# A change to a kernel

A Trainium2 kernel in raw Bass. Each change is traced through the code before it is run; then its result is given, and at the end why.

## The inputs

The reference program's inputs, by name, type and shape:

~~~text
x: float32 [8, 256, 512]
ctx_512: float32 [8, 256, 128]
L0_attn_W_qkv: float32 [512, 4096]
L0_attn_W_z: float32 [512, 2048]
L0_attn_W_b: float32 [512, 16]
L0_attn_W_a: float32 [512, 16]
L0_attn_conv_w: float32 [4096, 4]
L0_attn_dt_bias: float32 [16]
L0_attn_A_log: float32 [16]
L0_attn_norm_weight: float32 [128]
L0_attn_W_out: float32 [2048, 512]
L0_xattn_Wc: float32 [512, 512]
L0_xattn_bc: float32 [512]
L0_ffn_w_gate: float32 [2048, 512]
L0_ffn_w_up: float32 [2048, 512]
L0_ffn_w_down: float32 [512, 2048]
~~~

## The kernel

This version passes the check below. Parts that the changes do not touch are left out, as marked.

~~~python
from contextlib import ExitStack
import concourse.bass as bass
from concourse import mybir
F32 = mybir.dt.float32
F32R = mybir.dt.float32r
F16 = mybir.dt.float16
BF16 = mybir.dt.bfloat16
F8 = mybir.dt.float8e4
I32 = mybir.dt.int32
ALU = mybir.AluOpType
ACT = mybir.ActivationFunctionType
AX_X = mybir.AxisListType.X
P = 128
B, T, D = 8, 256, 512
KT = D // P
TT = B * T // P
HK, HV, DK = 8, 16, 128
PAIRS = B // 2
STEPS = HK * PAIRS
# ... lines 20 to 25 stand in the diff
def bcast(ap, dim, n):
    u = ap.unsqueeze(dim)
    shape = list(u.shape)
    shape[dim] = n
    return u.to_broadcast(shape)
def clear_semaphores(nc, first, last):
# ... lines 32 to 37 left out
def prepare(nc, ctx, ident, neg_half, x, W_b, W_a, conv_w, dt_bias, A_log, norm_weight):
    sh = Shared()
    def keep(name, shape, dt):
        return ctx.enter_context(nc.sbuf_tensor(name, shape, dt))
    sh.ident, sh.neg_half = ident, neg_half
    sh.ident16 = keep("ident16", [P, P], F16)
    sh.ones = keep("ones", [P, P], F32)
    sh.mask_ge = keep("mask_ge", [P, P], F32)
    sh.mask_gt = keep("mask_gt", [P, P], F32)
# ... lines 47 to 53 stand in the diff
    sh.norm_half = keep("norm_half", [P, 1], F32)
    sh.gates = keep("gates", [P, 2 * (STEPS + 1), 16], F32)
    with ExitStack() as st:
        def sb(name, shape, dt):
            return st.enter_context(nc.sbuf_tensor(name, shape, dt))
        def ps(name, shape, dt):
            return st.enter_context(nc.psum_tensor(name, shape, dt))
        def sem(name):
            return st.enter_context(nc.semaphore(name))
# ... lines 63 to 75 left out
        blocks = sb("blocks", [P, LEVELS + 2, P], F16)
# ... lines 77 to 94 left out
        x_in, small_in = [sem(f"x_in{k}") for k in range(2)], sem("small_in")
        const, consts_done = sem("const"), sem("consts_done")
        stat, ln_var, rstd_done, xn_done = sem("stat"), sem("ln_var"), sem("rstd_done"), sem("xn_done")
        transposed, xt_done, hi_done, lo_done = sem("transposed"), sem("xt_done"), sem("hi_done"), sem("lo_done")
        ba_ps, ba_done, ba_turned = sem("ba_ps"), sem("ba_done"), sem("ba_turned")
        gate_act, gate_dve, cum_ps = sem("gate_act"), sem("gate_dve"), sem("cum_ps")
        R = TT // 2
        BEFORE = 2
        with nc.Block() as block:
# ... lines 104 to 121 left out
            def _(pool):
# ... lines 123 to 127 left out
                def low_part(i, odd):
                    for k in range(2):
                        pool.wait_ge(hi_done, 2 * i + k + 1)
                        tok = bass.ds((2 * i + k) * P, P)
                        pool.tensor_tensor(sh.xn_lo[:, :, tok], xn_t[:, odd, k, :].rearrange("p (k t) -> p k t", k=KT),
                                           sh.xn_hi[:, :, tok].bitcast(F32), ALU.subtract).then_inc(lo_done, 1)
                pool.memset(sh.ones[:, :], 1.0).then_inc(const, 1)
                pool.memset(sh.neg_half[:, :], -0.5).then_inc(const, 1)
                pool.wait_ge(const, 2)
                pool.affine_select(out=sh.mask_ge[:, :], in_=sh.ones[:, :], compare_op=ALU.is_ge, fill=0.0, base=0,
                                   pattern=[[1, P]], channel_multiplier=-1).then_inc(const, 1)
                pool.wait_ge(const, 3)
                pool.affine_select(out=sh.ident[:, :], in_=sh.mask_ge[:, :], compare_op=ALU.is_ge, fill=0.0, base=0,
                                   pattern=[[-1, P]], channel_multiplier=1).then_inc(consts_done, 1)
                pool.sem_inc(lo_done, BEFORE)
# ... lines 143 to 150 left out
                pool.affine_select(out=sh.mask_gt[:, :], in_=sh.ones[:, :], compare_op=ALU.is_gt, fill=0.0, base=0,
                                   pattern=[[1, P]], channel_multiplier=-1).then_inc(const, 1)
                pool.affine_select(out=sh.mask_lt[:, :], in_=sh.ones[:, :], compare_op=ALU.is_gt, fill=0.0, base=0,
                                   pattern=[[-1, P]], channel_multiplier=1).then_inc(consts_done, 1)
                pool.memset(blocks[:, :, :], 1.0).then_inc(const, 1)
                pool.wait_ge(const, 5)
                for l in range(LEVELS + 1):
                    m = 2 ** l
                    v = blocks[:, l, :].rearrange("p (c w) -> p c w", w=m)
                    pool.affine_select(out=v, in_=v, compare_op=ALU.is_ge, fill=0.0, base=0,
                                       pattern=[[-m, P // m], [0, m]], channel_multiplier=1).then_inc(const, 1)
                pool.wait_ge(const, 5 + LEVELS + 1)
                for l in range(LEVELS + 1):
                    m = 2 ** l
                    v = blocks[:, l, :].rearrange("p (c w) -> p c w", w=m)
                    pool.affine_select(out=v, in_=v, compare_op=ALU.is_ge, fill=0.0, base=m - 1,
# ... lines 167 to 176 stand in the diff
                    for k in range(2):
                        dve.wait_ge(x_in[k], 16 * (i + 1))
                        dve.bn_stats(stats[:, k, :], x_sb[:, bass.ds(2 * i + k, 1), :].rearrange("p a d -> p (a d)"))
                    dve.drain()
                    for k in range(2):
                        dve.bn_aggr(moments[:, odd, k, :], stats[:, k, :]).then_inc(stat, 1)
                    for k in range(2):
# ... lines 184 to 186 left out
                        dve.tensor_scalar(var_eps[:, odd, k:k + 1], moments[:, odd, k, 1:2], LN_EPS, None,
                                          ALU.add).then_inc(ln_var, 1)
                def normalise(i, odd):
                    for k in range(2):
# ... lines 191 to 193 left out
                        dve.tensor_scalar(xn[:, k, :], x_sb[:, bass.ds(2 * i + k, 1), :].rearrange("p a d -> p (a d)"),
                                          moments[:, odd, k, 0:1], rstd[:, odd, k:k + 1],
                                          ALU.subtract, ALU.mult).then_inc(xn_done, 1)
# ... lines 197 to 220 left out
                dve.tensor_tensor(y[:, :, :], ps_ba[:, :, HV:], bcast(bias_row[:, :], 1, TT), ALU.add).then_inc(gate_dve, 1)
                dve.wait_ge(gate_act, 3)
                dve.tensor_scalar(beta[:, :, :], beta[:, :, :], 0.5, 0.5, ALU.mult, ALU.add).then_inc(gate_dve, 1)
                dve.tensor_scalar(u[:, :, :], ya[:, :, :], 1.0, None, ALU.add).then_inc(gate_dve, 1)
                dve.wait_ge(gate_dve, 3)
                dve.tensor_scalar(um1[:, :, :], u[:, :, :], -1.0, None, ALU.add).then_inc(gate_dve, 1)
# ... lines 227 to 229 left out
                dve.tensor_tensor(um1[:, :, :], um1[:, :, :], is0[:, :, :], ALU.add).then_inc(gate_dve, 1)
# ... lines 231 to 236 left out
                dve.tensor_tensor(ln_u[:, :, :], ln_u[:, :, :], is0[:, :, :], ALU.add).then_inc(gate_dve, 1)
# ... lines 238 to 240 left out
                dve.scalar_tensor_tensor(out=y[:, :, :], in0=y[:, :, :], scalar=0.0, in1=ln_u[:, :, :],
                                         op0=ALU.max, op1=ALU.add).then_inc(gate_dve, 1)
                dve.wait_ge(gate_dve, 11)
                dve.tensor_tensor(g[:, :, :], y[:, :, :], bcast(e_alog[:, :], 1, TT), ALU.mult).then_inc(gate_dve, 1)
# ... lines 245 to 249 left out
                dve.tensor_tensor(g_lo[:, :, :], g[:, :, :], g_hi[:, :, :].bitcast(F32), ALU.subtract).then_inc(gate_dve, 1)
# ... lines 251 to 260 left out
            def _(pe):
                def transposes(i):
                    for k in range(2):
# ... lines 264 to 266 left out
                        for c in range(KT):
                            last = pe.transpose(ps_t[k][:, c * P:(c + 1) * P], xn[:, k, c * P:(c + 1) * P], sh.ident[:, :])
# ... lines 269 to 276 left out
                pe.sem_inc(ba_ps, BEFORE)
# ... lines 278 to 288 left out
                for t in range(TT):
                    last = pe.transpose(ps_ba[:, t, :], ba_t[:, t, :], sh.ident[0:2 * HV, 0:2 * HV])
# ... lines 291 to 297 left out
            def _(act):
                def copy_turned(i, odd):
                    for k in range(2):
# ... lines 301 to 303 left out
                        act.activation(xn_t[:, odd, k, :], ps_t[k][:, :], ACT.Copy).then_inc(xt_done, 1)
                def copy_gates(i, odd):
                    act.wait_ge(ba_ps, i + 1 + BEFORE)
                    act.activation(ba_t[:, bass.ds(2 * i, 2), :], ps_bat[odd][:, :, :], ACT.Copy).then_inc(ba_done, 1)
                act.sem_inc(ba_done, BEFORE)
# ... lines 309 to 330 left out
def delta_rule(nc, sh, W_qkv, W_z, out_t):
    with ExitStack() as st:
        def sb(name, shape, dt):
            return st.enter_context(nc.sbuf_tensor(name, shape, dt))
        def sem(name):
            return st.enter_context(nc.semaphore(name))
# ... lines 337 to 341 left out
        S = range(2)
# ... lines 343 to 366 left out
        decay = [sb(f"decay{s}", [P, 4, P], F32) for s in S]
        kk_diag = [sb(f"kk_diag{s}", [P, 2, P], F32) for s in S]
        qk_diag = [sb(f"qk_diag{s}", [P, 2, P], F32) for s in S]
        kk_off = [sb(f"kk_off{s}", [P, P], F32) for s in S]
        qk_off = [sb(f"qk_off{s}", [P, P], F32) for s in S]
# ... lines 372 to 382 stand in the diff
        v = [sb(f"v{s}", [P, 4, P], F32) for s in S]
        w = [sb(f"w{s}", [P, 4, P], F32) for s in S]
        o = [sb(f"o{s}", [P, 4, P], F32) for s in S]
        w_decayed, o_off = kk_diag, qk_diag
        o_out = [sb(f"o_out{s}", [P, 2, T], F32) for s in S]
# ... lines 388 to 392 left out
        bank_a = [st.enter_context(nc.psum_tensor(f"bank_a{s}", [P, 4, P], F32)) for s in S]
        bank_b = [st.enter_context(nc.psum_tensor(f"bank_b{s}", [P, 4, P], F32)) for s in S]
        bank_c = [st.enter_context(nc.psum_tensor(f"bank_c{s}", [P, 4, P], F32)) for s in S]
        w_in = [sem(f"w_in{i}") for i in range(RAW)]
        w_hi_done, w_lo_done = sem("w_hi_done"), sem("w_lo_done")
        proj_ps = sem("proj_ps")
        proj_ev = sem("proj_ev")
        conv = sem("conv")
        th_done, silu_done = sem("th_done"), sem("silu_done")
        sq_done, ss_ps, ss_done, rn_done = sem("sq_done"), sem("ss_ps"), sem("ss_done"), sem("rn_done")
        r_split, diag_done, rk_ps, k_done = sem("r_split"), sem("diag_done"), sem("rk_ps"), sem("k_done")
        z_th_done, z_mul, z_done = sem("z_th_done"), sem("z_mul"), sem("z_done")
# ... lines 405 to 413 stand in the diff
        w_ps, w0_done, aw_ps, res_done, w_done = two("w_ps"), two("w0_done"), two("aw_ps"), two("res_done"), two("w_done")
        wd_done, yz_ps, v2_done, vr_done, off_done = (two("wd_done"), two("yz_ps"), two("v2_done"), two("vr_done"),
                                                      two("off_done"))
        o_ps, o0_done, o1_done, oss_done, ovar = two("o_ps"), two("o0_done"), two("o1_done"), two("oss_done"), two("ovar")
        opow, oscale, on_done, ot_ps, out_done, out_dma = (two("opow"), two("oscale"), two("on_done"), two("ot_ps"),
                                                           two("out_done"), two("out_dma"))
        with nc.Block() as zero:
            @zero.sync
            def _(sp):
# ... lines 423 to 425 left out
                for s in S:
                    sp.sem_inc(out_dma[s], 16 * FIRST)
            @zero.tensor
            def _(pe):
                pe.sem_inc(rk_ps, FIRST)
            @zero.scalar
            def _(act):
                for s in S:
                    act.sem_inc(o0_done[s], FIRST)
            @zero.gpsimd
            def _(pool):
                pool.memset(qkv[:, :, :], 0.0)
                pool.memset(z_silu[:, :, :], 0.0)
                pool.memset(k_unit[:, :], 0.0)
# ... lines 440 to 445 stand in the diff
            def _(dve):
                dve.memset(conv_in[:, :, :, :], 0.0)
                for z in (z_raw, z_th):
                    dve.memset(z[:, :, :], 0.0)
                dve.memset(q_scale[:, :, :], 0.0)
                for done in (conv, k_done, *o1_done, *res_done):
                    dve.sem_inc(done, FIRST)
        with nc.Block() as block:
# ... lines 454 to 484 left out
            def _(pe):
                def project(n, g, p, first, last):
                    tok = bass.ds(N2 * p, N2)
                    for part in range(first, last):
                        j, k = part // KT, part % KT
                        if k == 0:
# ... lines 491 to 493 left out
                            elif j < 4:
# ... lines 495 to 497 left out
                        cols = slice(P * j, P * j + P)
# ... lines 499 to 513 left out
                def scores(n):
                    pe.wait_ge(k_done, n + FIRST)
                    blocks = [(slice(T * s, T * s + P), slice(T * s + P, T * s + T), slice(T * s, T * s + T)) for s in S]
                    for s in S:
                        b0, b1, both = blocks[s]
                        pe.wait_ge(o0_done[s], n + FIRST)
                        pe.matmul(bank_a[s][:, 0:2, :], k_unit[:, b0], k_unit[:, both], start=True, stop=True)
                        pe.matmul(bank_a[s][:, 2, :], k_unit[:, b1], k_unit[:, b1], start=True,
                                  stop=True).then_inc(kk_ps[s], 1)
                    for s in S:
                        b0, b1, both = blocks[s]
                        pe.wait_ge(res_done[s], 2 * n + FIRST)
                        pe.matmul(bank_b[s][:, 0:2, :], k_unit[:, b0], qkv[:, 0, both], start=True, stop=True)
                        pe.matmul(bank_b[s][:, 2, :], k_unit[:, b1], qkv[:, 0, b1], start=True,
                                  stop=True).then_inc(qk_ps[s], 1)
                def values(n):
                    for s in S:
                        pe.wait_ge(kk_off_done[s], n + 1)
                        pe.wait_ge(silu_done, 3 * n + 1)
                        for hb in range(4):
                            k, e = hb // 2, hb % 2
                            at = T * s + P * k
                            last = pe.transpose(bank_a[s][:, hb, :], qkv[:, 2 + e, at:at + P], sh.ident[:, :])
                        last.then_inc(v_ps[s], 1)
                def first_inverse(n):
# ... lines 539 to 554 stand in the diff
                        pe.wait_ge(r_done[s], LEVELS * n + l + 1)
                        if l == 0:
# ... lines 557 to 571 stand in the diff
                    else:
                        pe.wait_ge(vr_done[s], n + 1)
                    for e in range(2):
                        last = pe.matmul(bank_c[s][:, e, :], inv_r[s][:, 2 * k + e, :], v_r[s][:, e, :],
                                         start=True, stop=True)
                    last.then_inc(w_ps[s], 1)
                def residual(n, k, s):
# ... lines 579 to 583 left out
                    for e in range(2):
                        last = pe.matmul(bank_b[s][:, e, :], ia_t[s][:, 2 * k + e, :], w[s][:, 2 * k + e, :],
                                         start=True, stop=True)
                    last.then_inc(aw_ps[s], 1)
                def correct(n, k, s):
                    pe.wait_ge(res_done[s], 2 * n + k + 1 + FIRST)
                    for e in range(2):
                        last = pe.matmul(bank_c[s][:, e, :], inv_r[s][:, 2 * k + e, :], resid[s][:, e, :],
                                         start=True, stop=True)
                    last.then_inc(w_ps[s], 1)
                def between(n, s):
                    pe.wait_ge(wd_done[s], n + 1)
                    pe.matmul(bank_b[s][:, 0:2, :], kk_off[s][:, :], w_decayed[s][:, :, :], start=True, stop=True)
                    pe.matmul(bank_b[s][:, 2:4, :], qk_off[s][:, :], w_decayed[s][:, :, :], start=True,
                              stop=True).then_inc(yz_ps[s], 1)
                def outputs(n, k, s):
                    pe.wait_ge(w_done[s], 2 * n + k + 1)
                    bank = bank_c[s] if k else bank_a[s]
                    for e in range(2):
                        last = pe.matmul(bank[:, e, :], attn_t[s][:, 2 * k + e, :], w[s][:, 2 * k + e, :],
# ... lines 604 to 617 left out
                def to_channels(n, projects):
                    for s in S:
# ... lines 620 to 622 left out
                        for e in range(2):
                            for k in range(2):
                                last = pe.transpose(proj[s][:, (2 * e + k) * P:(2 * e + k + 1) * P], o[s][:, 2 * k + e, :],
                                                    sh.ident[:, :])
                        last.then_inc(ot_ps[s], 1)
                def step(n, g, p):
# ... lines 629 to 638 left out
                    for l in range(LEVELS):
# ... lines 640 to 680 left out
            def _(act):
                def tile_copy(n, j):
                    act.wait_ge(proj_ps, TILES * n + j + 1)
                    src = proj[j % 2][:, :]
                    if j < 4:
                        by_batch = src.rearrange("p (b t) -> p b t", b=2)
                        act.wait_ge(conv, CONVS * n + FIRST)
                        act.activation(conv_in[:, j, :, TAPS - 1:], by_batch, ACT.Copy)
                        act.wait_ge(*((qk_ps[1], n + 1) if j < 2 else (v_ps[1], n + 1)))
                        act.activation(qkv[:, j, :].rearrange("p (b t) -> p b t", b=2), by_batch, ACT.Copy,
                                       scale=taps[:, j, TAPS - 1:]).then_inc(proj_ev, 1)
                    else:
                        act.wait_ge(z_done, n + 1 + FIRST)
                        act.activation(z_raw[:, j - 4, :], src, ACT.Copy).then_inc(proj_ev, 1)
                def split(g, j):
                    act.wait_ge(w_in[j % RAW], 16 * (TILES // RAW * g + j // RAW + 1))
                    act.activation(w_hi[:, :, P * j:P * j + P], w_raw[j % RAW][:, :, :], ACT.Copy).then_inc(w_hi_done, 1)
                def squares(n):
                    for s in S:
# ... lines 700 to 706 stand in the diff
                    for s in S:
                        act.wait_ge(d_ps[s], n + 1)
                        act.activation(decay[s][:, :, :], proj[s][:, :].rearrange("p (h t) -> p h t", h=4),
                                       ACT.Exp).then_inc(decay_done[s], 1)
                    squares(n)
# ... lines 712 to 714 left out
                    for s in S:
                        act.wait_ge(kk_done[s], n + 1)
                        act.activation(kk_off[s][:, :], bank_a[s][:, 1, :], ACT.Copy).then_inc(kk_off_done[s], 1)
                    for s in S:
                        act.wait_ge(qk_done[s], n + 1)
                        act.activation(qk_off[s][:, :], bank_b[s][:, 1, :], ACT.Copy).then_inc(qk_off_done[s], 1)
                    if project:
# ... lines 722 to 746 stand in the diff
                            if l == 3:
                                act.wait_ge(conv, CONVS * n + CONVS // 2 + FIRST)
                                act.wait_ge(silu_done, 3 * n + 1)
                                act.activation(th[:, :, :], qkv[:, 0:2, :], ACT.Tanh).then_inc(th_done, 1)
                            if next_g is not None and l in (0, 1, 5):
                                split(next_g, l if l < 2 else 2)
                    def w_copy(k):
                        for s in S:
                            act.wait_ge(w_ps[s], 4 * n + 2 * k + 1)
                            act.activation(w[s][:, 2 * k:2 * k + 2, :], bank_c[s][:, 0:2, :],
                                           ACT.Copy).then_inc(w0_done[s], 1)
                    w_copy(0)
                    if project:
                        act.wait_ge(silu_done, 3 * n + 3)
                        act.activation(th[:, :, :], qkv[:, 0:2, :], ACT.Square).then_inc(sq_done, 1)
# ... lines 762 to 764 left out
                    for s in S:
                        act.wait_ge(v2_done[s], n + 1)
                        act.activation(v_r[s][:, :, :], v[s][:, 2:4, :], ACT.Copy).then_inc(vr_done[s], 1)
                    for s in S:
                        for e in range(2):
                            last = act.activation(o_off[s][:, e, :], bank_b[s][:, 2 + e, :], ACT.Copy,
# ... lines 771 to 777 left out
                    for s in S:
                        act.wait_ge(o_ps[s], 2 * n + 1)
                        act.activation(o[s][:, 0:2, :], bank_a[s][:, 0:2, :], ACT.Copy).then_inc(o0_done[s], 1)
# ... lines 781 to 792 left out
            def _(dve):
                def tap(n, j, k):
# ... lines 795 to 800 left out
                    dve.scalar_tensor_tensor(out=out, in0=conv_in[:, j, :, k:k + T], scalar=taps[:, j, k:k + 1], in1=out,
                                             op0=ALU.mult, op1=ALU.add).then_inc(conv, 1)
                def silu(n, i):
                    tiles, places = (slice(2, 4), slice(0, 2)) if i == 0 else (slice(i - 1, i), slice(i - 1, i))
                    dve.wait_ge(th_done, 2 * n + (1 if i == 0 else 2))
                    dve.scalar_tensor_tensor(out=qkv[:, tiles, :], in0=th[:, places, :], scalar=1.0, in1=qkv[:, tiles, :],
                                             op0=ALU.add, op1=ALU.mult).then_inc(silu_done, 1)
                def split(j, count):
                    dve.wait_ge(w_hi_done, count)
                    cols = slice(P * j, P * j + P)
                    dve.tensor_tensor(w_lo[:, :, cols], w_raw[j % RAW][:, :, :], w_hi[:, :, cols].bitcast(F32),
                                      ALU.subtract).then_inc(w_lo_done, 1)
# ... lines 813 to 817 left out
                def variances(n):
                    for s in S:
                        dve.wait_ge(oss_done[s], n + 1)
                        dve.wait_ge(gate_done, 4 * n + 1)
                        dve.tensor_tensor(o_var[s][:, :].rearrange("p (k e) -> p k e", k=2),
                                          o_ss[s][:, :].rearrange("p (k e) -> p k e", k=2),
                                          bcast(q_last[:, 1, 2 * s:2 * s + 2], 2, 2), ALU.mult).then_inc(ovar[s], 1)
                    for s in S:
                        dve.wait_ge(ovar[s], 2 * n + 1)
                        dve.tensor_scalar(o_var[s][:, :], o_var[s][:, :], 1.0 / DK, EPS, ALU.mult, ALU.add).then_inc(ovar[s], 1)
# ... lines 828 to 846 left out
                def step(n, project, next_g):
                    for s in S:
                        dve.wait_ge(kk_ps[s], n + 1)
                        dve.tensor_tensor(kk_diag[s][:, :, :], bank_a[s][:, 0:3:2, :], bcast(sh.mask_gt[:, :], 1, 2),
                                          ALU.mult).then_inc(kk_done[s], 1)
                        dve.wait_ge(decay_done[s], n + 1)
                        dve.wait_ge(kk_done[s], n + 1)
                        dve.wait_ge(ia_done[s], n + FIRST)
                        for hb in range(4):
                            last = dve.scalar_tensor_tensor(out=a_t[s][:, hb, :], in0=decay[s][:, hb, :],
                                                            scalar=gate[:, s, hb:hb + 1], in1=kk_diag[s][:, hb // 2, :],
# ... lines 858 to 865 stand in the diff
                    variances(n)
                    for s in S:
                        dve.wait_ge(qk_ps[s], n + 1)
                        dve.tensor_tensor(qk_diag[s][:, :, :], bank_b[s][:, 0:3:2, :], bcast(sh.mask_ge[:, :], 1, 2),
                                          ALU.mult).then_inc(qk_done[s], 1)
                    silu(n, 0)
                    def attention(s):
                        dve.wait_ge(qk_done[s], n + 1)
                        for hb in range(4):
                            dve.scalar_tensor_tensor(out=attn_t[s][:, hb, :], in0=decay[s][:, hb, :],
                                                     scalar=gate[:, s, hb:hb + 1], in1=qk_diag[s][:, hb // 2, :],
                                                     op0=ALU.mult, op1=ALU.mult)
                    if project:
                        tap(n, 0, 0)
# ... lines 880 to 887 stand in the diff
                            attention(0)
                        if project:
                            if l in (1, 2):
                                tap(n, 1, l - 1)
                                tap(n, 0, l)
# ... lines 893 to 899 left out
                    def take_residual(k):
                        for s in S:
                            dve.wait_ge(aw_ps[s], 2 * n + k + 1)
                            dve.tensor_tensor(resid[s][:, 0:2, :], v[s][:, 2 * k:2 * k + 2, :], bank_b[s][:, 0:2, :],
                                              ALU.subtract).then_inc(res_done[s], 1)
                    def add_correction(k, s):
                        dve.wait_ge(w_ps[s], 4 * n + 2 * k + 2)
                        wk = w[s][:, 2 * k:2 * k + 2, :]
                        dve.tensor_tensor(wk, wk, bank_c[s][:, 0:2, :], ALU.add).then_inc(w_done[s], 1)
# ... lines 909 to 924 left out
                    if project:
                        dve.wait_ge(ss_ps, n + 1)
                        dve.tensor_scalar(sumsq[:, :], proj[0][:, 0:8], EPS, None, ALU.add).then_inc(ss_done, 1)
                    v_tap(2, 2)
                    for s in S:
                        dve.wait_ge(yz_ps[s], n + 1)
                        for e in range(2):
                            last = dve.scalar_tensor_tensor(out=v[s][:, 2 + e, :], in0=bank_b[s][:, e, :],
                                                            scalar=gate[:, s, 4 + e:5 + e], in1=v[s][:, 2 + e, :],
                                                            op0=ALU.mult, op1=ALU.add)
# ... lines 935 to 949 left out
                    for s in S:
                        dve.wait_ge(o_ps[s], 2 * n + 2)
                        dve.wait_ge(off_done[s], n + 1)
                        dve.tensor_tensor(o[s][:, 2:4, :], bank_c[s][:, 0:2, :], o_off[s][:, :, :],
                                          ALU.subtract).then_inc(o1_done[s], 1)
# ... lines 955 to 974 left out
            def _(pool):
                def normalise(n):
# ... lines 977 to 979 left out
                    for s in S:
                        pool.wait_ge(opow[s], n + 1)
                        pool.tensor_tensor(o_scale[s][:, :].rearrange("p (k e) -> p k e", k=2),
                                           o_pow[s][:, :].rearrange("p (k e) -> p k e", k=2),
                                           bcast(q_last[:, 0, 2 * s:2 * s + 2], 2, 2), ALU.mult).then_inc(oscale[s], 1)
                    for s in S:
                        pool.wait_ge(oscale[s], n + 1)
                        pool.tensor_tensor(o[s][:, :, :], o[s][:, :, :], bcast(o_scale[s][:, :], 2, P),
# ... lines 988 to 994 left out
                def step(n, project):
                    normalise(n)
                    for s in S:
                        pool.wait_ge(a_done[s], n + 1)
                        pool.tensor_tensor(ia_t[s][:, :, :], a_t[s][:, :, :], bcast(sh.ident[:, :], 1, 4),
                                           ALU.add).then_inc(ia_done[s], 1)
# ... lines 1001 to 1003 left out
                    pool.tensor_tensor(z_silu[:, :, :], z_th[:, :, :], z_raw[:, :, :], ALU.add).then_inc(z_done, 1)
                    if project:
# ... lines 1006 to 1015 left out
                        pool.tensor_tensor(r_lo[:, :], r_norm[:, 4:8], r_hi[:, :].bitcast(F32), ALU.subtract).then_inc(r_split, 1)
# ... lines 1017 to 1028 left out
def attend(nc, ident, neg_half, x, ctx_in, out_t, W_out, Wc, bc, w_gate, w_up, w_down, x2_dram, xq_dram, wq_dram):
    HEADS, GROUPS, HD = 16, 4, 32
# ... lines 1031 to 1041 left out
    with ExitStack() as st:
        def sb(name, shape, dt):
            return st.enter_context(nc.sbuf_tensor(name, shape, dt))
        def sem(name):
            return st.enter_context(nc.semaphore(name))
        def two(name):
            return [sem(f"{name}{u}") for u in U]
# ... lines 1049 to 1102 left out
        wo_in = [sem(f"wo_in{i}") for i in range(4)]
        wo_hi_done, wo_lo_done = sem("wo_hi_done"), sem("wo_lo_done")
        wc_in, wc_ps, wc_t_done, wc_hi_done, wc_done = (sem("wc_in"), sem("wc_ps"), sem("wc_t_done"), sem("wc_hi_done"),
                                                        sem("wc_done"))
        k_zero, ctx_k_in, ctx_v_in, rep_done, k_ps, k_done = (sem("k_zero"), sem("ctx_k_in"), sem("ctx_v_in"),
                                                              sem("rep_done"), sem("k_ps"), sem("k_done"))
        o_in, o_hi_done, o_lo_done, o_used = two("o_in"), two("o_hi_done"), two("o_lo_done"), sem("o_used")
# ... lines 1110 to 1121 left out
        wq_in, wq_dma = [sem(f"wq_in{i}") for i in range(RAW)], two("wq_dma")
        wq_blocks, wq_scaled, wq_steps, wq_round, wq_done = (sem("wq_blocks"), sem("wq_scaled"), sem("wq_steps"),
                                                             sem("wq_round"), sem("wq_done"))
# ... lines 1125 to 1129 left out
        with nc.Block() as block:
            @block.sync
            def _(sp):
# ... lines 1133 to 1150 left out
                def load_chunk(b, i):
# ... lines 1152 to 1154 left out
                    if i < 4:
                        rows = (w_gate, w_up)[i // 2].rearrange("(n p) d -> n p d", p=P)
# ... lines 1157 to 1250 left out
            def _(pe):
# ... lines 1252 to 1275 left out
                def keys(b, half):
# ... lines 1277 to 1281 left out
                    for i in range(2):
                        for k in range(2):
                            rows = k_rep[:, k, 2 * half + i, :, :].rearrange("p j d -> p (j d)")
# ... lines 1285 to 1383 left out
            def _(act):
                def split(b, u, e):
                    act.wait_ge(o_in[e], 16 * (2 * b + u + 1))
                    act.wait_ge(*((y_ps[1 - u], b + u) if e else (o_used, 2 * b + u)))
                    act.activation(o_hi[e][:, :, :], o_raw[e][:, :, :], ACT.Copy).then_inc(o_hi_done[e], 1)
# ... lines 1389 to 1395 left out
                def queries(b, u):
                    act.wait_ge(t_ps[u], b + 1)
                    act.wait_ge(s_ps[u], GROUPS * b)
                    act.activation(q_t[u][:, :, :], ps_t[:, :].rearrange("p (k t) -> p k t", k=KT),
                                   ACT.Copy).then_inc(q_done[u], 1)
                def keys(b, half):
# ... lines 1402 to 1404 left out
                    for j in range(PER):
                        rows = slice(HD * j, HD * j + HD)
# ... lines 1407 to 1421 left out
                def turned(b, c, u):
                    act.wait_ge(pt_ps[u], GROUPS * b + c + 1)
                    act.wait_ge(pv_ps[u], GROUPS * b + c)
                    act.activation(probs_t[u][:, 0, :, :].rearrange("p j s -> p (j s)"), ps_s[u][0][:, :],
                                   ACT.Copy).then_inc(pt0_done[u], 1)
                def mixed(b, u):
                    act.wait_ge(pv_ps[u], GROUPS * (b + 1))
                    act.wait_ge(c_ps[u], b)
                    act.activation(mix_hi[u][:, :, :], ps_v[u][:, :, :], ACT.Copy).then_inc(mhi_done[u], 1)
# ... lines 1431 to 1458 left out
                for i in range(WP):
                    act.wait_ge(wo_in[i % 4], 16 * (i // 4 + 1))
                    act.activation(wo_hi[:, 2 * i:2 * i + 2, :], wo_raw[i % 4], ACT.Copy).then_inc(wo_hi_done, 1)
# ... lines 1462 to 1466 left out
                for o in range(KT):
# ... lines 1468 to 1472 left out
                    act.activation(turned_rows, ps_t[:, :].rearrange("p (k t) -> p k t", k=KT), ACT.Copy).then_inc(wc_t_done, 1)
                    act.wait_ge(wc_t_done, o + 1)
                    act.activation(wc_hi[:, :, cols], turned_rows, ACT.Copy).then_inc(wc_hi_done, 1)
# ... lines 1476 to 1493 left out
            def _(dve):
                def split(b, u, e):
                    dve.wait_ge(o_hi_done[e], 2 * b + u + 1)
                    dve.tensor_tensor(o_lo[e][:, :, :], o_raw[e][:, :, :], o_hi[e][:, :, :].bitcast(F32),
                                      ALU.subtract).then_inc(o_lo_done[e], 1)
                def residual(b, u):
# ... lines 1500 to 1502 left out
                    dve.tensor_tensor(x1[u][:, :], x_in[u][:, :], ps_y[:, :], ALU.add).then_inc(x1_done[u], 1)
                def variance(b, u):
# ... lines 1505 to 1509 left out
                    dve.tensor_scalar(var_eps[u][:, :], moments[u][:, 1:2], LN_EPS, None, ALU.add).then_inc(var_done[u], 1)
# ... lines 1511 to 1533 left out
                def mixed(b, u):
                    dve.wait_ge(mhi_done[u], b + 1)
                    dve.tensor_tensor(mix_lo[u][:, :, :], ps_v[u][:, :, :], mix_hi[u][:, :, :].bitcast(F32),
                                      ALU.subtract).then_inc(mlo_done[u], 1)
                def finish(b, u):
# ... lines 1539 to 1541 left out
                    dve.tensor_tensor(x2[u][:, :], ps_t[:, :], x1b[u][:, :], ALU.add).then_inc(x2_done[u], 1)
                def token_variance(b, u):
# ... lines 1544 to 1548 left out
                    dve.tensor_scalar(q_var[u][:, :], q_moments[u][:, 1:2], LN_EPS, None, ALU.add).then_inc(q_var_done[u], 1)
# ... lines 1550 to 1650 left out
                for i in range(WP):
                    dve.wait_ge(wo_hi_done, i + 1)
                    part = slice(2 * i, 2 * i + 2)
                    dve.tensor_tensor(wo_lo[:, part, :], wo_raw[i % 4], wo_hi[:, part, :].bitcast(F32),
                                      ALU.subtract).then_inc(wo_lo_done, 1)
# ... lines 1656 to 1660 left out
                for o in range(KT):
                    dve.wait_ge(wc_hi_done, o + 1)
                    cols = slice(P * o, P * o + P)
                    dve.tensor_tensor(wc_lo[:, :, cols], wc_t[o % 2][:, :].rearrange("p (k t) -> p k t", k=KT),
                                      wc_hi[:, :, cols].bitcast(F32), ALU.subtract).then_inc(wc_done, 1)
# ... lines 1666 to 1690 left out
            def _(pool):
# ... lines 1692 to 1695 left out
                def bias(b, u):
                    pool.wait_ge(x1_done[u], b + 1)
                    pool.wait_ge(x2_done[u], b)
                    pool.tensor_tensor(x1b[u][:, :], x1[u][:, :], bc_row[:, :], ALU.add).then_inc(x1b_done[u], 1)
# ... lines 1700 to 1712 left out
                def chunk(b, i):
                    scales = b is not None
                    n = CHUNKS * b + i if scales else B * CHUNKS
                    if scales:
# ... lines 1717 to 1719 left out
                        pool.tensor_tensor(by_block(wq_y[i % 2][:, :]), by_block(wq_raw[i % RAW][:, :]),
                                           bcast(wq_inv[i % 2][:, :], 2, QB), ALU.mult).then_inc(wq_scaled, 1)
                    if not scales or not isinstance(b, int) or n > 0:
# ... lines 1723 to 1726 left out
                        pool.tensor_tensor(wq_t[:, :], wq_y[j][:, :], wq_step[:, :], ALU.add).then_inc(wq_round, 1)
                        pool.wait_ge(wq_round, 2 * n - 1)
                        pool.tensor_tensor(wq_t[:, :], wq_t[:, :], wq_step[:, :], ALU.subtract).then_inc(wq_round, 1)
# ... lines 1730 to 1773 left out
def feed_forward(nc, ident_f32, x2_dram, xq_dram, wq_dram, out):
    I = 4 * D
# ... lines 1776 to 1783 left out
    with ExitStack() as st:
        def sb(name, shape, dt):
            return st.enter_context(nc.sbuf_tensor(name, shape, dt))
        def sem(name):
            return st.enter_context(nc.semaphore(name))
        def two(name):
            return [sem(f"{name}{u}") for u in U]
        ident = sb("ident_b", [P, P], BF16)
# ... lines 1792 to 1811 left out
        id_done = sem("id_done")
        wgu_in, wd_in = [sem(f"wgu_in{i}") for i in range(B)], [sem(f"wd_in{i}") for i in range(B)]
        wt_ps, wt_done = two("wt_ps"), two("wt_done")
        xq_in, x2_in, y_dma = two("xqf_in"), two("x2f_in"), two("y_dma")
        xq_ps, xqt_done = sem("xq_ps"), sem("xqt_done")
        g_ps, silu_done, in_done = sem("g_ps"), sem("gsilu_done"), sem("in_done")
        i_blocks, i8_done, iq_done = sem("i_blocks"), [two(f"i8_done{u}") for u in U], sem("iq_done")
        iq_ps, iqt_done = two("iq_ps"), two("iqt_done")
        d_ps, y_done = sem("dn_ps"), sem("y_done")
# ... lines 1821 to 1837 left out
        with nc.Block() as block:
# ... lines 1839 to 1945 left out
            def _(act):
                def tokens(m, u):
# ... lines 1948 to 1951 left out
                    act.activation(xq_t[u][:, :, :], ps_x[:, :, :], ACT.Copy).then_inc(xqt_done, 1)
# ... lines 1953 to 1958 left out
                def turned(m, u, h):
# ... lines 1960 to 1963 left out
                    act.activation(iq_t[u][:, HALF * h:HALF * h + HALF, :], ps_q[h][:, :, :], ACT.Copy).then_inc(iqt_done[h], 1)
                def slot(m, u, this, last, following):
# ... lines 1966 to 1977 left out
                    if isinstance(m, int) and 2 * m + u == 0:
                        for b in range(0, B, 2):
                            act.wait_ge(wt_ps[0], B + b // 2 + 1)
                            act.activation(down_t[:, 2 * b:2 * b + 2, :],
                                           ps_q[0][:, :, :].rearrange("p (k r) c -> p k (r c)", k=2),
                                           ACT.Copy).then_inc(wt_done[0], 1)
# ... lines 1984 to 1988 left out
            def _(dve):
# ... lines 1990 to 2016 left out
                def residual(m, u):
# ... lines 2018 to 2021 left out
                    dve.tensor_tensor(y[u][:, :], ps_d[:, :], x2[u][:, :], ALU.add).then_inc(y_done, 1)
# ... lines 2023 to 2044 left out
            def _(pool):
                pool.tensor_copy(ident[:, :], ident_f32[:, :]).then_inc(id_done, 1)
# ... lines 2047 to 2055 left out
def decoder(nc, x, ctx_512, W_qkv, W_z, W_b, W_a, conv_w, dt_bias, A_log, norm_weight, W_out, Wc, bc, w_gate, w_up, w_down,
# ... lines 2057 to 2061 left out
    with ExitStack() as always:
        ident = always.enter_context(nc.sbuf_tensor("ident", [P, P], F32))
# ... lines 2064 to 2091 left out
~~~

## The check

Each version is built for the chip and then run in the instruction-level simulator with its race detector on. The run must end, and the outputs must be finite and agree with the reference within bounds. A version can fail by a data race, a semaphore race, a deadlock, NaN or inf, wrong values, a read of memory that it has not written, or a refusal by the build. The simulator fills memory that was never written with NaN and refuses most reads of bytes that still belong to an earlier tile. The race detector takes semaphore waits and drains, with what follows from them, as order. Queue order serves between TensorE's matmuls and transposes, except in the row-tile case below; on another engine it does not order a compute instruction's write after an earlier compute instruction's read, whatever the distance. It also counts as data races, when nothing orders them, two engines on one PSUM bank and 32-partition quadrant, reads included; two matmuls from different row tiles of one tiling mode into one bank and quadrant; and two Pool instructions in which different Q7 cores both read or both write the same 16 partitions, the cores being counted from each operand's start partition. A wait on an engine's compute instruction covers its earlier compute instructions. Most reads of SBUF or PSUM bytes last written under another tensor's name are refused, padding included.

## Change 1, to the kernel above

~~~diff
--- before.py
+++ after.py
@@ -20,6 +20,8 @@
 W_COLS = 6 * P
 TAPS = 4
 LEVELS = 6
+H = P // 2
+HALVES = (slice(0, H), slice(H, P))
 LN_EPS = 1e-5
 EPS = 1e-6
 MAX_DECAY = 1e4
@@ -47,7 +49,7 @@
     sh.mask_lt = keep("mask_lt", [P, P], F32)
     sh.ones_r = keep("ones_r", [P, P], F32R)
     sh.mask_lt_r = keep("mask_lt_r", [P, P], F32R)
-    sh.join_mask = keep("join_mask", [P, LEVELS + 1, P], F16)
+    sh.join_mask = keep("join_mask", [P, LEVELS, H], F16)
     sh.xn_hi = keep("xn_hi", [P, KT, B * T], F32R)
     sh.xn_lo = keep("xn_lo", [P, KT, B * T], F32R)
     sh.conv_half = keep("conv_half", [P, 4 * HK, TAPS], F32)
@@ -167,10 +169,15 @@
                                        pattern=[[m, P // m], [0, m]], channel_multiplier=-1).then_inc(const, 1)
                 pool.wait_ge(const, 5 + 2 * (LEVELS + 1))
                 pool.tensor_copy(sh.ident16[:, :], blocks[:, 0, :]).then_inc(const, 1)
-                pool.tensor_tensor(sh.join_mask[:, :, :], blocks[:, 0:LEVELS + 1, :], blocks[:, 1:, :],
-                                   ALU.subtract).then_inc(const, 1)
-                pool.wait_ge(const, 7 + 2 * (LEVELS + 1))
-                pool.tensor_tensor(sh.join_mask[:, :, :], sh.join_mask[:, :, :], bcast(sh.ident16[:, :], 1, LEVELS + 1), ALU.add)
+                made = 6 + 2 * (LEVELS + 1)
+                for rows in HALVES:
+                    pool.wait_ge(const, made)
+                    pool.tensor_tensor(sh.join_mask[rows, :, :], blocks[rows, 0:LEVELS, rows], blocks[rows, 1:LEVELS + 1, rows],
+                                       ALU.subtract).then_inc(const, 1)
+                    pool.wait_ge(const, made + 1)
+                    pool.tensor_tensor(sh.join_mask[rows, :, :], sh.join_mask[rows, :, :],
+                                       bcast(sh.ident16[rows, rows], 1, LEVELS), ALU.add).then_inc(const, 1)
+                    made += 2
             @block.vector
             def _(dve):
                 def variance(i, odd):
@@ -372,11 +379,13 @@
         a_t = [sb(f"a_t{s}", [P, 4, P], F32) for s in S]
         ia_t = [sb(f"ia_t{s}", [P, 4, P], F32) for s in S]
         attn_t = [sb(f"attn_t{s}", [P, 4, P], F32) for s in S]
-        a_half = [sb(f"a_half{s}", [P, 4, P], F16) for s in S]
+        a_half = [sb(f"a_half{s}", [P, 4, H], F16) for s in S]
+        a_low = [sb(f"a_low{s}", [P, 4, H], F16) for s in S]
         g_mask = [sb(f"g_mask{s}", [P, 2, 4, P], F32R) for s in S]
-        inv_t = [sb(f"inv_t{s}", [P, 4, P], F16) for s in S]
-        inv = [sb(f"inv{s}", [P, 4, P], F16) for s in S]
-        i_less_r = [sb(f"i_less_r{s}", [P, 4, P], F16) for s in S]
+        inv_t = [sb(f"inv_t{s}", [P, 4, H], F16) for s in S]
+        inv = [sb(f"inv{s}", [P, 4, H], F16) for s in S]
+        i_less_r = [sb(f"i_less_r{s}", [P, 4, H], F16) for s in S]
+        squared = sb("squared", [P, P], F32)
         inv_r = [sb(f"inv_r{s}", [P, 4, P], F32R) for s in S]
         v_r = [sb(f"v_r{s}", [P, 2, P], F32R) for s in S]
         resid = v_r
@@ -405,9 +414,12 @@
         gate_done = sem("gate_done")
         def two(name):
             return [sem(f"{name}{s}") for s in S]
+        def folded(bank):
+            return bank[:, 0:2, :].rearrange("p a (h c) -> p (a h) c", h=2)
         kk_ps, qk_ps, d_ps, mask_done = two("kk_ps"), two("qk_ps"), two("d_ps"), two("mask_done")
         kk_done, qk_done, kk_off_done, qk_off_done = two("kk_done"), two("qk_done"), two("kk_off_done"), two("qk_off_done")
         decay_done, a_done, half_done, ia_done = two("decay_done"), two("a_done"), two("half_done"), two("ia_done")
+        low_done, quarter_go = two("low_done"), sem("quarter_go")
         v_ps, v_done, x0_done, t0_ps = two("v_ps"), two("v_done"), two("x0_done"), two("t0_ps")
         r_ps, r_done, x_ps, x_done, t_ps, t_done = (two("r_ps"), two("r_done"), two("x_ps"), two("x_done"), two("t_ps"),
                                                     two("t_done"))
@@ -440,6 +452,7 @@
                 pool.memset(r_norm[:, :], 0.0)
                 for s in S:
                     pool.memset(o[s][:, :, :], 0.0)
+                    pool.memset(inv_r[s][H:, :, 0:H].bitcast(F32), 0.0)
                 for done in (z_done, z_mul, *ia_done):
                     pool.sem_inc(done, FIRST)
             @zero.vector
@@ -539,16 +552,26 @@
                     for s in S:
                         pe.wait_ge(x0_done[s], n + 1)
                         pe.wait_ge(qk_off_done[s], n + 1)
+                        pe.sem_inc(quarter_go, 1)
                         for hb in range(4):
-                            last = pe.transpose(bank_b[s][:, :, :].bitcast(F16)[:, hb // 2, P * (hb % 2):P * (hb % 2) + P],
-                                                inv_t[s][:, hb, :], sh.ident16[:, :])
+                            for rows in HALVES:
+                                last = pe.transpose(bank_b[s][rows, 0, :].bitcast(F16)[:, H * hb:H * hb + H],
+                                                    inv_t[s][rows, hb, :], sh.ident16[rows, rows])
                         last.then_inc(t0_ps[s], 1)
                 def level_r(n, l):
                     for s in S:
                         pe.wait_ge(t_done[s], LEVELS * n + l + 1)
+                        if l == LEVELS - 1:
+                            pe.wait_ge(low_done[s], n + 1)
+                        pe.sem_inc(quarter_go, 1)
                         for hb in range(4):
-                            last = pe.matmul(bank_c[s][:, hb, :], a_half[s][:, hb, :], inv[s][:, hb, :],
-                                             start=True, stop=True)
+                            if l == LEVELS - 1:
+                                last = pe.matmul(folded(bank_c[s])[H:, hb, :], a_low[s][0:H, hb, :], inv[s][0:H, hb, :],
+                                                 start=True, stop=True)
+                            else:
+                                for rows in HALVES:
+                                    last = pe.matmul(folded(bank_c[s])[rows, hb, :], a_half[s][rows, hb, :],
+                                                     inv[s][rows, hb, :], start=True, stop=True)
                         last.then_inc(r_ps[s], 1)
                 def level_x(n, l):
                     for s in S:
@@ -557,15 +580,23 @@
                             pe.wait_ge(v_done[s], n + 1)
                         else:
                             pe.wait_ge(x_done[s], LEVELS * n + l)
-                        for hb in range(4):
-                            last = pe.matmul(bank_a[s][:, hb, :], i_less_r[s][:, hb, :], inv_t[s][:, hb, :],
-                                             start=True, stop=True)
-                        last.then_inc(x_ps[s], 1)
-                        if l < LEVELS - 1:
+                        pe.sem_inc(quarter_go, 1)
+                        if l == LEVELS - 1:
                             for hb in range(4):
-                                last = pe.matmul(bank_b[s][:, hb, :], inv_t[s][:, hb, :], i_less_r[s][:, hb, :],
+                                last = pe.matmul(folded(bank_a[s])[0:H, hb, :], i_less_r[s][H:, hb, :], inv_t[s][H:, hb, :],
                                                  start=True, stop=True)
+                            last.then_inc(x_ps[s], 1)
+                        else:
+                            for hb in range(4):
+                                for rows in HALVES:
+                                    last = pe.matmul(folded(bank_b[s])[rows, hb, :], inv_t[s][rows, hb, :],
+                                                     i_less_r[s][rows, hb, :], start=True, stop=True)
                             last.then_inc(t_ps[s], 1)
+                            for hb in range(4):
+                                for rows in HALVES:
+                                    last = pe.matmul(folded(bank_a[s])[rows, hb, :], i_less_r[s][rows, hb, :],
+                                                     inv_t[s][rows, hb, :], start=True, stop=True)
+                            last.then_inc(x_ps[s], 1)
                 def solve(n, k, s):
                     if k == 0:
                         pe.wait_ge(x_done[s], LEVELS * (n + 1))
@@ -700,7 +731,7 @@
                         act.wait_ge(o0_done[s], n + FIRST)
                         act.wait_ge(o1_done[s], n + FIRST)
                         for hb in range(4):
-                            last = act.activation(inv_r[s][:, hb, :], o[s][:, hb, :], ACT.Square,
+                            last = act.activation(squared[:, :], o[s][:, hb, :], ACT.Square,
                                                   accum_out=o_ss[s][:, hb:hb + 1])
                         last.then_inc(oss_done[s], 1)
                 def step(n, project, next_g):
@@ -722,25 +753,33 @@
                         tile_copy(n, 0)
                     for s in S:
                         act.wait_ge(t0_ps[s], n + 1)
-                        act.activation(inv[s][:, :, :].rearrange("p (a h) c -> p a (h c)", a=2),
-                                       bank_b[s][:, 0:2, :].bitcast(F16), ACT.Copy).then_inc(t_done[s], 1)
+                        act.activation(inv[s][:, :, :].rearrange("p h c -> p (h c)"),
+                                       bank_b[s][:, 0, :].bitcast(F16), ACT.Copy).then_inc(t_done[s], 1)
                     for s in S:
                         act.wait_ge(v_ps[s], n + 1)
                         act.activation(v_r[s][:, :, :], bank_a[s][:, 0:2, :], ACT.Copy)
                         act.activation(v[s][:, :, :], bank_a[s][:, :, :], ACT.Copy).then_inc(v_done[s], 1)
+                    for s in S:
+                        act.wait_ge(a_done[s], n + 1)
+                        act.activation(a_low[s][0:H, :, :], a_t[s][0:H, :, H:], ACT.Copy).then_inc(low_done[s], 1)
                     if project:
                         tile_copy(n, 1)
                     for l in range(LEVELS):
                         for s in S:
                             if l < LEVELS - 1:
                                 act.wait_ge(t_ps[s], (LEVELS - 1) * n + l + 1)
-                                act.activation(inv[s][:, :, :], bank_b[s][:, :, :], ACT.Copy).then_inc(t_done[s], 1)
+                                act.activation(inv[s][:, :, :], folded(bank_b[s]), ACT.Copy).then_inc(t_done[s], 1)
                         for s in S:
                             act.wait_ge(x_ps[s], LEVELS * n + l + 1)
-                            if l < LEVELS - 1:
-                                act.activation(inv_t[s][:, :, :], bank_a[s][:, :, :], ACT.Copy).then_inc(x_done[s], 1)
+                            if l < LEVELS - 2:
+                                act.activation(inv_t[s][:, :, :], folded(bank_a[s]), ACT.Copy).then_inc(x_done[s], 1)
+                            elif l == LEVELS - 2:
+                                for rows in HALVES:
+                                    act.activation(inv_r[s][rows, :, rows], folded(bank_a[s])[rows, :, :], ACT.Copy)
+                                act.activation(inv_t[s][H:, :, :], folded(bank_a[s])[H:, :, :], ACT.Copy).then_inc(x_done[s], 1)
                             else:
-                                act.activation(inv_r[s][:, :, :], bank_a[s][:, :, :], ACT.Copy).then_inc(x_done[s], 1)
+                                act.activation(inv_r[s][0:H, :, H:], folded(bank_a[s])[0:H, :, :],
+                                               ACT.Copy).then_inc(x_done[s], 1)
                         if project:
                             if l in (2, 4):
                                 tile_copy(n, 1 + l // 2)
@@ -858,8 +897,10 @@
                                                             op0=ALU.mult, op1=ALU.mult)
                         last.then_inc(a_done[s], 1)
                         dve.wait_ge(a_done[s], n + 1)
-                        dve.tensor_tensor(a_half[s][:, :, :], a_t[s][:, :, :], bcast(sh.ident[:, :], 1, 4),
-                                          ALU.add).then_inc(half_done[s], 1)
+                        for rows in HALVES:
+                            last = dve.tensor_tensor(a_half[s][rows, :, :], a_t[s][rows, :, rows],
+                                                     bcast(sh.ident[rows, rows], 1, 4), ALU.add)
+                        last.then_inc(half_done[s], 1)
                         dve.wait_ge(half_done[s], n + 1)
                         dve.tensor_tensor(inv_t[s][:, :, :], a_half[s][:, :, :], bcast(sh.join_mask[:, 0, :], 1, 4),
                                           ALU.mult).then_inc(x0_done[s], 1)
@@ -880,8 +921,12 @@
                     for l in range(LEVELS):
                         for s in S:
                             dve.wait_ge(r_ps[s], LEVELS * n + l + 1)
-                            dve.tensor_tensor(i_less_r[s][:, :, :], bank_c[s][:, :, :],
-                                              bcast(sh.join_mask[:, l + 1, :], 1, 4), ALU.mult).then_inc(r_done[s], 1)
+                            if l == LEVELS - 1:
+                                dve.tensor_scalar(i_less_r[s][H:, :, :], folded(bank_c[s])[H:, :, :], -1.0, None,
+                                                  ALU.mult).then_inc(r_done[s], 1)
+                            else:
+                                dve.tensor_tensor(i_less_r[s][:, :, :], folded(bank_c[s]),
+                                                  bcast(sh.join_mask[:, l + 1, :], 1, 4), ALU.mult).then_inc(r_done[s], 1)
                         if l == 0:
                             gated(n)
                         if l == 5:
~~~

### Trace

1. Hunks in order.
- Constants `H` = 64 and `HALVES`.
- `join_mask` shrinks to [128, 6, 64].
- Pool builds `join_mask` per half, with waits on `const`.
- `a_half`, `inv_t`, `inv`, `i_less_r` become [128, 4, 64]; new `a_low` and `squared`.
- `folded(bank)` views 256 fp32 columns as 4 × 64; new semaphores `low_done`, `quarter_go`.
- Zero block: Pool memsets `inv_r[s][H:, :, 0:H]`.
- `first_inverse`, `level_r`: half transposes and matmuls into `bank_b`, `bank_c`; level 5 reads `a_low`.
- `level_x`: `bank_b` (`t_ps`) now precedes `bank_a` (`x_ps`); level 5 writes `bank_a[0:H]` only.
- `squares` dumps into `squared`.
- ScalarE: folded copies, the `a_low` copy, `inv_r` written in three pieces.
- VectorE: `a_half` per half; level 5 negates `bank_c[H:]`.

2. `const` counts in `prepare`. Two memsets give 2, `mask_ge` 3, `mask_gt` 4, `blocks` 5, two loops of 7 give 19, the `ident16` copy gives 20. `made = 6 + 14 = 20` agrees. Half 0: wait 20, subtract (21), wait 21, add (22). Half 1: wait 22, subtract (23), wait 23, add (24). Do instructions starting at partition 64 meet unordered ones starting at 0? With cores counted from the start partition, core 0 of half 1 handles partitions 64-79, which core 4 handled in the `ident16` copy. The wait for 22 covers all earlier Pool instructions, and nothing follows on Pool in this block. Closed by `pool.wait_ge(const, made)`.

3. The same question in the zero block. The Pool sequence is memsets of `qkv`, `z_silu`, `k_unit`, `r_norm`, then for s = 0 `pool.memset(o[s][:, :, :], 0.0)` and `pool.memset(inv_r[s][H:, :, 0:H].bitcast(F32), 0.0)`, then the same for s = 1.
- `o[0]` is [128, 4, 128] from partition 0: core 4 writes partitions 64-79, core 7 writes 112-127.
- `inv_r[0][H:]` starts at partition 64: counted from that start, core 0 writes 64-79 and core 3 writes 112-127.
- `o[1]` follows and returns core 4 to 64-79.

None of these memsets carries `then_inc`, and the hunk shows no wait or drain between them; the `sem_inc` lines come after the loop. The Trainium skill, "GPSIMD Engine Reference", states that consecutive Pool instructions are no barrier between Q7 cores. The check counts two Pool instructions in which different cores both write the same 16 partitions as a data race, and its wording is by partitions, not by bytes. Before the change the `o[s]` memsets started at partition 0, so the cores matched. Finding: the new memset and its neighbours form such a pair on every schedule.

4. Is the new memset a legal operand? It is an fp32 view of an F32R tensor in SBUF on Pool, starting at partition 64, written under the name `inv_r`. `solve` reads those bytes as a float32r matmul operand. On whether the build demands a float32r-typed writer, the Trainium skill does not say; this stays an open risk of refusal.

5. Coverage of `inv_r`. At l = 4 ScalarE writes `inv_r[rows, :, rows]` for both halves; at l = 5 it writes `[0:H, :, H:]`; the memset supplies `[H:, :, 0:H]`, and `squares` no longer overwrites it. `x_done` rises once per level, 6 per step. `solve` waits `LEVELS * (n + 1)`: 6 at n = 0, 192 at n = 31, which covers the earlier l = 4 writes. All four quarters have a writer.

6. Row tiles in PSUM. For l = 0..4, row tile 0 writes partitions 0-63 (quadrants 0, 1) and row tile 64 writes 64-127 (quadrants 2, 3), so the quadrants differ. At l = 5 `level_r` uses row tile 0 into `bank_c[H:]`, last written by row tile 64 at l = 4. Between them stand `r_ps`, the VectorE read, and `pe.wait_ge(r_done[s], LEVELS * n + l + 1)` in `level_x(4)`. At l = 5 `level_x` uses row tile 64 into `bank_a[0:H]` after `pe.wait_ge(x_done[s], LEVELS * n + l)`, which follows `x_ps` of l = 4. Both crossings are ordered by semaphores. Every matmul has `start=True, stop=True` on its own columns, so nothing accumulates.

7. Transposes. `bank_b[s][rows, 0, :].bitcast(F16)` has 256 slots; hb = 0..3 writes [0, 64) up to [192, 256). The Trainium skill, "PSUM — Partial Sum Buffer", requires even runs on 4-byte boundaries for 2-byte transposes; the offsets are 128·hb bytes. ScalarE copies the 256 slots into `inv` (4 × 64), and the shapes match.

8. Reordered `level_x`. `bank_b` is rewritten after `level_r` waited `t_done` ≥ 6n + l + 1, the ScalarE copy of its earlier content; `t_done` gains 1 + 5 = 6 per step. ScalarE overwrites `inv` after `t_ps`, which follows the `level_r` reads in TensorE order. It overwrites `inv_t` after `x_ps`, now the last of both groups that read it. ScalarE reads `bank_b` while TensorE writes `bank_a`, a different tensor and bank. No hazard remains here.

9. `a_low`. It is written on partitions 0-63 after `act.wait_ge(a_done[s], n + 1)` and read on the same partitions after `low_done` ≥ n + 1. The previous step's TensorE read precedes `x_ps` at l = 5, which ScalarE waited for. VectorE rewrites `a_t` after `decay_done[s]` ≥ n + 1, a later ScalarE instruction than the previous `a_low` copy. `a_done` does not depend on later ScalarE work, so no cycle forms.

10. `squared`. Eight Square activations per step (s = 0, 1; hb = 0..3) write the same [128, 128] tile, four at a time with no wait. Nothing reads it. The check names write-after-read for engines other than TensorE and grants queue order explicitly only to TensorE, so write-after-write here is a possible second race, later than step 3.

11. `quarter_go` is incremented 2 × 13 times per step, 858 in all, and no printed line waits on it, so no wait is ambiguous. The lines of `clear_semaphores` are left out.

12. Values. `mask_gt` keeps column > partition, so `a_t` is upper triangular with blocks U11, A12, U22. Level 5 forms A12ᵀ·U11⁻ᵀ, negates it, and as `lhsT` against `inv_t[H:]` gives −U11⁻¹·A12·U22⁻¹, the upper right block of the inverse. `join_mask` indices run 0..5 of 6. The algebra holds.

13. Weighing. Counts, coverage and algebra close. A build refusal over the fp32 memset of an F32R tensor would come first but has no support in a stated rule. The Pool memset from partition 64 beside full-height memsets in the zero block matches a stated race rule, on every schedule and before any step runs; the shared `squared` writes would be a race of the same class later. The forecast is a data race at `pool.memset(inv_r[s][H:, :, 0:H]...)`.

Verdict before the run: it fails with a data race (chance of passing: 17 in 100).

### Result

The version failed with a data race.

~~~text
RaceCondition: Serialization hazard (Pool instruction with Q7 core 4 writing SBUF partitions 64-79 then Pool instruction with Q7 core 0 writing SBUF partitions 64-79): the earlier instruction is Pool instruction #68 and engine Pool is only synchronized with Pool instructions through #63 when the current instruction issues; two Q7 cores both reading, or both writing, the same 16 SBUF partitions at the same time can corrupt data and hang the Pool engine (seen on trn2 hardware). Make the Pool engine wait for the earlier instruction's completion before it issues the current one.
Earlier instruction:
I-761 :  PL Memset out=[dt.float32@o0_set:[[512, 128], [1, 512]]] mode=Const constant=0 
Current instruction:
I-762 :  PL Memset out=[dt.float32@inv_r0_set+32768:[[512, 64], [128, 4], [1, 64]]] mode=Const constant=0 
~~~

## Trying a fix

Step 3 found this. Instruction #68 (I-761) is the `o[0]` memset, whose core 4 serves partitions 64-79; the new `inv_r[0]` memset (I-762) starts at partition 64, so core 0 serves them. Starting it at partition 0 matches its neighbours and also cures `inv_r[0]` before `o[1]`.

~~~diff
--- before.py
+++ after.py
@@ -453,5 +453,5 @@
                 for s in S:
                     pool.memset(o[s][:, :, :], 0.0)
-                    pool.memset(inv_r[s][H:, :, 0:H].bitcast(F32), 0.0)
+                    pool.memset(inv_r[s][:, :, 0:H].bitcast(F32), 0.0)
                 for done in (z_done, z_mul, *ia_done):
                     pool.sem_inc(done, FIRST)
~~~

All printed Pool memsets of the zero block now start at partition 0, so each core keeps its own 16 partitions. The extra zeros in `inv_r[0:H, :, 0:H]` are overwritten by ScalarE at l = 4, before `solve` reads them, and no count or space changes. The half-height Pool work in `prepare` already has its waits. The main remaining risk is the shared `squared` tile, rewritten in ScalarE queue order; faults in the long main block may also have been hidden. Chance of passing: 74 in 100.

The patched version failed with a data race.

~~~text
RaceCondition: Single-core race (core 0)
WRITE(squared) without proper synchronization with prior op WRITE(squared) which is Activation instruction #40, but this WRITE is only synchronized with Activation instructions through #34.
Prior Instruction I-2067 : ACT Activation wait:S[o1_done0]>=R[Activation_tmp_2059] out=[dt.float32@squared_set:[[128, 128], [1, 128]], dt.float32@o_ss0_set:[[4, 128], [1, 1]]] in=[dt.float32@o0_set:[[512, 128], [1, 128]], 0, 1, 0] func=ActivationFunctionType.Square 
Current Instruction I-2068 : ACT Activation out=[dt.float32@squared_set:[[128, 128], [1, 128]], dt.float32@o_ss0_set+1:[[4, 128], [1, 1]]] in=[dt.float32@o0_set+128:[[512, 128], [1, 128]], 0, 1, 0] func=ActivationFunctionType.Square 
~~~

### A second try, on top of the first

The first fault is gone; the run now shows a second one that it hid, which step 12's predecessors, numbers 10 and 13, suspected. I-2067 (prior, Activation instruction #40) and I-2068 (current) are the Square activations for s = 0, hb = 0 and hb = 1. Both write all of `squared`, and the current one is synchronized only through #34, since the waits stand outside the `hb` loop. The change redirected the output from separate `inv_r[s][:, hb, :]` slices to one tile. The s = 1 group repeats the slip. A repair needs order or separate places. Eight slices, indexed by s and hb, remove every overlap within a step; between steps, `o0_done[s]`, incremented by ScalarE after the previous squares, orders reuse. Drains would also do, but slices keep the original discipline.

~~~diff
--- before.py
+++ after.py
@@ -386,5 +386,5 @@
         inv = [sb(f"inv{s}", [P, 4, H], F16) for s in S]
         i_less_r = [sb(f"i_less_r{s}", [P, 4, H], F16) for s in S]
-        squared = sb("squared", [P, P], F32)
+        squared = sb("squared", [P, 8, P], F32)
         inv_r = [sb(f"inv_r{s}", [P, 4, P], F32R) for s in S]
         v_r = [sb(f"v_r{s}", [P, 2, P], F32R) for s in S]
@@ -732,5 +732,5 @@
                         act.wait_ge(o1_done[s], n + FIRST)
                         for hb in range(4):
-                            last = act.activation(squared[:, :], o[s][:, hb, :], ACT.Square,
+                            last = act.activation(squared[:, 4 * s + hb, :], o[s][:, hb, :], ACT.Square,
                                                   accum_out=o_ss[s][:, hb:hb + 1])
                         last.then_inc(oss_done[s], 1)
~~~

No two Square outputs of a step overlap, and `o0_done[s]` covers the previous step's. `squared` grows from 512 to 4096 bytes per partition, by 3584. The change had saved 4096 on half-width tiles and 1024 on `join_mask` and spent 1024 on `a_low` and 512 on `squared`, a net 3584, so the total returns to the passing kernel's. Space should fit. The risk left is a third fault among the half-size matmuls and copies, not yet reached. Chance of passing: 75 in 100.

The patched version passed the check.

The run confirms both patches together; no run tested the second alone, and the patched version was not run on a chip. The Pool memsets now share a start partition, and each Square output has its own place or an ordered reuse, so both faults are cured. Nothing printed reads `squared`, so the overlapping writes that the second patch removes could spoil no printed result. The slices give up the 3584 bytes per partition saved; a drain between Squares would keep them. "step 12's predecessors, numbers 10 and 13" is wrong: 13 follows 12.

## Why change 1 failed

Two rules decide the case. From the check and the first message: two Pool instructions in which different Q7 cores both read, or both write, the same 16 partitions need a wait or an explicit drain between them, even on different tensors. In the passing kernel the unwaited `o[s]` memsets were protected by all starting at partition 0. The message reports corruption and hangs seen on trn2.

From the check as the second run shows it: ScalarE queue order does not order two writes of the same bytes, even of a tile that nothing printed reads. Before the change, the slices of `inv_r[s]` kept them apart.

The trace in hindsight. Steps 3 and 10 decided it and hold; the second run turned step 10's possible race into a reported one. Step 12 is loose in notation: its U11 and U22 are diagonal blocks of the identity plus `a_t`, since `a_t` alone is strictly upper triangular. The doubt of step 4 is settled for the build: the failing version was built and ran, and the patched version, which passed, also memsets an fp32 view of `inv_r`. Step 9's claim that `decay_done` follows the previous `a_low` copy, and step 11's claim about `quarter_go`, rested partly on left-out lines.

To carry over. When a change adds a Pool instruction or moves an operand's start, compare the start partitions with those of the unwaited Pool instructions around it, whatever tensors they touch. Where different cores would both read, or both write, the same 16 partitions, a wait, an explicit drain or a common start is needed. When a change turns separate output slices into one shared scratch tile, ask what orders the writes to it, even if nothing reads them.
